# A change to a kernel

A Trainium2 kernel in raw Bass. Each change is traced through the code before it is run; then its result is given, and at the end why.

## The inputs

From the reference program:

~~~python
kernel_name = 'mk_adaln_d1_jaxref_r2_58bae6'
_drawn_inputs = setup_inputs
def setup_inputs(seed: int=0):
    np.random.seed(seed)
    _w = jnp.asarray
    def _L0_attn_setup():
        import jax, jax.numpy as jnp
        import numpy as np
        B, T, D, H = (4, 512, 512, 16)
        key = jax.random.key(seed)
        ks = jax.random.split(key, 7)
        x = jax.random.normal(ks[0], (B, T, D), dtype=jnp.float32)
        scale = 0.02
        Wq = jax.random.normal(ks[1], (D, D), dtype=jnp.float32) * scale
        Wk = jax.random.normal(ks[2], (D, D), dtype=jnp.float32) * scale
        Wv = jax.random.normal(ks[3], (D, D), dtype=jnp.float32) * scale
        bq = jax.random.normal(ks[4], (D,), dtype=jnp.float32) * scale
        bk = jax.random.normal(ks[5], (D,), dtype=jnp.float32) * scale
        bv = jax.random.normal(ks[6], (D,), dtype=jnp.float32) * scale
        temperature = jnp.ones((H, 1, 1), dtype=jnp.float32)
        return {'x': x, 'Wq': Wq, 'bq': bq, 'Wk': Wk, 'bk': bk, 'Wv': Wv, 'bv': bv, 'temperature': temperature}
    _L0_attn_in = _L0_attn_setup()
    def _L0_ffn_setup():
        import jax, jax.numpy as jnp
        import numpy as np
        CAPACITY_FACTOR = 0.5
        key = jax.random.key(seed)
        ks = jax.random.split(key, 5)
        B, S, D, F = (4, 2048, 512, 2048)
        scale_in = 1.0 / np.sqrt(D)
        scale_ff = 1.0 / np.sqrt(F)
        return {'hidden_states': jax.random.normal(ks[0], (B, S, D), dtype=jnp.float32), 'w_router': jax.random.normal(ks[1], (D,), dtype=jnp.float32) * scale_in, 'W1': jax.random.normal(ks[2], (D, F), dtype=jnp.float32) * scale_in, 'b1': jnp.zeros((F,), dtype=jnp.float32), 'W2': jax.random.normal(ks[3], (F, D), dtype=jnp.float32) * scale_ff, 'b2': jnp.zeros((D,), dtype=jnp.float32)}
    _L0_ffn_in = _L0_ffn_setup()
    _L0_c = _w((lambda *s: np.random.randn(*s).astype(np.float32) * 0.05)(8, 512))
    _L0_wmod = _w((lambda *s: np.random.randn(*s).astype(np.float32) * 0.05)(512, 6 * 512) * 512 ** (-0.5))
    _d = {'L0_attn_x': _L0_attn_in['x'], 'L0_attn_Wq': _L0_attn_in['Wq'], 'L0_attn_bq': _L0_attn_in['bq'], 'L0_attn_Wk': _L0_attn_in['Wk'], 'L0_attn_bk': _L0_attn_in['bk'], 'L0_attn_Wv': _L0_attn_in['Wv'], 'L0_attn_bv': _L0_attn_in['bv'], 'L0_attn_temperature': _L0_attn_in['temperature'], 'L0_ffn_w_router': _L0_ffn_in['w_router'], 'L0_ffn_W1': _L0_ffn_in['W1'], 'L0_ffn_b1': _L0_ffn_in['b1'], 'L0_ffn_W2': _L0_ffn_in['W2'], 'L0_ffn_b2': _L0_ffn_in['b2'], 'L0_c': _L0_c, 'L0_wmod': _L0_wmod}
    _x0 = _d['L0_attn_x']
    _d['L0_attn_x'] = jax.random.normal(jax.random.fold_in(jax.random.key(seed), 1), (8, 1024, 512), dtype=_x0.dtype)
    del _x0
    return _d
def setup_inputs(seed=0):
    import zlib
    import numpy as np
    out = dict(_drawn_inputs(seed))
    spreads = {'L0_attn_temperature': (1.0, 0.6), 'L0_ffn_b1': (0.0, 0.8), 'L0_ffn_b2': (0.0, 0.711)}
    factors = {'L0_attn_Wq': 6.634,
     'L0_attn_bq': 8.0,
     'L0_attn_Wk': 7.442,
     'L0_attn_bk': 8.0,
     'L0_attn_Wv': 7.631,
     'L0_attn_bv': 8.0}
    for name, (base, spread) in spreads.items():
        noise = np.random.default_rng([zlib.crc32(name.encode()), seed]).standard_normal(out[name].shape)
        drawn = base * np.exp(spread * noise) if base else spread * noise
        out[name] = jnp.asarray(drawn.astype(out[name].dtype))
    for name, factor in factors.items():
        out[name] = (out[name] * factor).astype(out[name].dtype)
    return out
~~~

## The kernel

This version passes the check below. Parts that the changes do not touch are left out, as marked.

~~~python
from contextlib import ExitStack
import concourse.bass as bass
from concourse import mybir
P = 128
B, T, D = 8, 1024, 512
H = 16
DH = D // H
F = 2048
KEEP = T // 2
CC = D // P
FC = F // P
HG = P // DH
TG = HG * DH * 2
SUBS = 2
PAIRS = SUBS * (T // P)
GB = T // TG
NG = B * GB
NQ = T // P
WS = 64.0
EPS = 1e-5
SLOTS = 3
PROBS = 8
BIG = 1.0e6
GATE_MIN = 0.25
TB = T // P
# ... lines 26 to 28 left out
AX = mybir.AxisListType
F32 = mybir.dt.float32
# ... lines 31 to 43 stand in the diff
        self.tok_i = sb("tok_i", [P, B * TB], I32)
        self.e_neg = sb("e_neg", [P, B * TB])
        self.tokens = sb("tokens", [P, B * TB, 2])
        self.tok8 = sb("tok8", [P, TB, 2])
        self.cmp_out = sb("cmp_out", [P, T], BF16)
        self.tie_out = sb("tie_out", [P, P], BF16)
        self.before = sb("before", [P, TB])
# ... lines 51 to 65 left out
    own = t * P
# ... lines 67 to 71 left out
    own = t * P
# ... lines 73 to 96 left out
def block_phases(nc, x, w_qkv, b_qkv, temperature, w_router, w_ffn, c, w_mod, out, h_rows, mod_rows, sel_rows, score_rows, r):
    scores = r.scores
# ... lines 99 to 103 left out
    x_g = x.rearrange("b (g s h d t) c -> (b g) h t d s c", g=GB, s=SUBS, h=2, t=2)
    out_g = out.rearrange("b (g s h d t) c -> (b g) h t d s c", g=GB, s=SUBS, h=2, t=2)
    h_g = h_rows.rearrange("(n s h d t) c -> n h t d s c", n=NG, s=SUBS, h=2, t=2)
    with ExitStack() as ctx:
        def sb(name, shape, dt):
            return ctx.enter_context(nc.sbuf_tensor(name, shape, dt))
        def pb(name, shape):
            return ctx.enter_context(nc.psum_tensor(name, shape, F32))
        def sem(name):
            return ctx.enter_context(nc.semaphore(name))
        W_LEN, H_LEN, S_LEN, KV_LEN = 2 * CC * D, 2 * CC * 2 * P, 2 * HG * 2 * D, 4 * D
# ... lines 115 to 119 left out
        ident = sb("ident", [P, P], F32)
        bq_col = sb("bq_col", [P, CC], F32)
        k_bias = sb("k_bias", [P, GB, D], F32)
        v_bias = sb("v_bias", [P, D], F32)
        router_row = sb("router_row", [P, D], F32)
        temp_all = sb("temp_all", [P, H], F32)
        temp_col = sb("temp_col", [P, GB], F32)
        tempw_col = sb("tempw_col", [P, GB], F32)
        mod_table = sb("mod_table", [P, B + 1, 2 * CC], F32)
        mod_now = sb("mod_now", [P, 2 * CC], F32)
# ... lines 130 to 132 left out
        xt = [room3[:, (i + 1) // 2, 2 * ((i + 1) % 2):2 * ((i + 1) % 2) + 2, :] for i in range(3)] + [sb("xt3", [P, SUBS, D], F32)]
# ... lines 134 to 140 left out
        k16, v16 = (room2[:, S_LEN + i * KV_LEN:S_LEN + (i + 1) * KV_LEN].rearrange("p (a n) -> p a n", a=2) for i in range(2))
        hT32 = room2[:, S_LEN + 2 * KV_LEN:S_LEN + 3 * KV_LEN].bitcast(F32).rearrange("p (c n) -> p c n", c=CC)
        kv32 = [room2[:, S_LEN + 3 * KV_LEN + i * 2 * D:S_LEN + 3 * KV_LEN + (i + 1) * 2 * D].bitcast(F32) for i in range(2)]
        stacks = [room2[:, 0:S_LEN].rearrange("p (k h n) -> p k h n", k=2, h=HG), sb("stacks1", [P, 2, HG, 2 * D], F16)]
        qT = [sb(f"qT{i}", [P, CC, 2 * P], F32) for i in range(2)]
        qn = sb("qn", [P, 2, 2, 2, DH], F32)
        probs = sb("probs", [P, PROBS, T], F32)
# ... lines 148 to 153 left out
        var2 = sb("var2", [P, SUBS], F32)
        nmean2 = sb("nmean2", [P, SUBS], F32)
        rstd2 = sb("rstd2", [P, SUBS], F32)
        hbuf = sb("hbuf", [P, 2, SUBS, D], F32)
        base = sb("base", [P, 2, SUBS, D], F32)
# ... lines 159 to 169 stand in the diff
        w1_16 = room1[:].rearrange("p (z c n) -> p z c n", z=2, c=CC)
        w2_16 = room2[:].rearrange("p (z f n) -> p z f n", z=2, f=FC)
# ... lines 172 to 198 left out
        s_s8 = sem("s_s8")
# ... lines 200 to 215 left out
        s_out = [sem(f"s_out{i}") for i in range(2)]
        s_c = sem("s_c")
# ... lines 218 to 224 stand in the diff
        s_modst = sem("s_modst")
        s_stk = [[[sem(f"s_stk{k}{i}{s}") for s in range(SUBS)] for i in range(2)] for k in range(2)]
# ... lines 227 to 230 left out
        s_v = sem("s_v")
        s_wsplit = sem("s_wsplit")
        s_ce = sem("s_ce")
# ... lines 234 to 247 stand in the diff
        s_agg1 = sem("s_agg1")
# ... lines 249 to 255 left out
        kv_pe = sem("kv_pe")
        kv_evac = sem("kv_evac")
        kv_bias = sem("kv_bias")
        kv_hi = sem("kv_hi")
        kv_split = sem("kv_split")
# ... lines 261 to 272 left out
        s_dot = sem("s_dot")
        s_var2 = sem("s_var2")
        s_r2 = sem("s_r2")
        s_xh2 = sem("s_xh2")
# ... lines 277 to 288 stand in the diff
        LAG = 4
        def ring_at(p, h2):
            u = 2 * p + h2
# ... lines 292 to 303 left out
        LAST = B - 1
# ... lines 305 to 313 left out
        def n_of(bb, par, per, off):
# ... lines 315 to 355 stand in the diff
                sp.wait_ge(kv_split, split_count)
                for hq in heads:
                    for blk in range(P // DH):
                        sp.dma_start(stacks[m_par][DH * blk:DH * (blk + 1), k, hq, :],
                                     src[DH * hq:DH * (hq + 1), parts[blk], :]).then_inc(s_stk[k][m_par][hq // 2], 16)
            def store_rows(n, par):
                for h2 in range(2):
                    for t in range(2):
                        at = DH * (2 * h2 + t)
# ... lines 365 to 383 stand in the diff
                with nc.allow_non_contiguous_dma(reason="number and weight of 512 tokens"):
                    sp.wait_ge(r.s_sel, n_of(bb, par, 16 * TB, 16 * TB))
# ... lines 386 to 433 left out
            sp.wait_ge(s_sc, 16 * B)
            load_scores(1)
            for j in range(4, 6):
# ... lines 437 to 443 stand in the diff
            sp.wait_ge(s_sc, 16 * (B + 1))
            def ffn(bb, par, first, last, peeled):
                sp.wait_ge(y_done, n_of(bb, par, KT, 0) + 1)
                sp.dma_start(gb_row[:, par], mod_rows[bb * 2 + par, 3].partition_broadcast(P)).then_inc(s_gb[par], 16)
# ... lines 448 to 458 left out
        def _(pe):
# ... lines 460 to 497 left out
            def products(p):
                i = p % NQ
                for h2 in range(2):
                    for half in range(2):
                        at = DH * (2 * h2 + half)
                        mm = nc.tensor.matmul(acc[at:at + DH, :], qn[:, (p // 2) % 2, p % 2, h2, :],
                                              probs[:, (2 * p + h2) % PROBS, half * D:(half + 1) * D],
                                              start=(i == 0), stop=(i == NQ - 1))
                return mm
            pe.wait_ge(s_id, 2)
            pe.wait_ge(s_c, 16)
# ... lines 509 to 554 stand in the diff
                if cc == 0:
                    pe.wait_ge(s_gh[par], bb * (16 * KT) + 16 * KT)
                for kt in range(KT):
                    mm = nc.tensor.transpose(dst[:, kt * P:(kt + 1) * P], hs[par][:, kt, cc * P:(cc + 1) * P], ident[:])
                mm.then_inc(ft_pe, 1)
            def body(b, last):
                for g in range(GB):
                    n4 = b * (GB * 4) + 4 * (g + 1)
                    n2 = b * (GB * 2) + 2 * (g + 1)
                    nxt = (g + 1) % 2
# ... lines 565 to 635 left out
            def ffn(bb, par, first, last, peeled):
# ... lines 637 to 639 left out
                for f in range(FC):
# ... lines 641 to 643 left out
                    if not last and f >= FC - CC:
                        cc, nb, npar = f - (FC - CC), bb + (par == 1), 1 - par
                        if first and cc == 1:
                            pe.wait_ge(acc_free, 2 * NG + 1)
                        if cc >= 2:
                            pe.wait_ge(ft_lo, n_of(nb, npar, CC, cc - 1))
                        transpose_kept(nb, npar, cc, aux[cc % 2])
                ff2_of(bb, par, FC - 1)
# ... lines 652 to 661 stand in the diff
                    act.wait_ge(kv_split, free)
                nc.scalar.activation(kv32[kk % 2][:], src, ACT.Identity,
                                     scale=tempw_col[:, g:g + 1] if kk < 2 else 1.0 / WS).then_inc(kv_evac, 1)
# ... lines 665 to 671 left out
            def evac_q(par, s, count, src=pj[:]):
                act.wait_ge(q_pe, count)
                for ci in range(2):
                    cc = 2 * s + ci
                    a = nc.scalar.activation(qT[par][:, cc, :], src[:, ci * 2 * P:(ci + 1) * 2 * P], ACT.Identity,
                                             bias=bq_col[:, cc:cc + 1], scale=1.0 / WS)
                a.then_inc(q_evac, 1)
            def exp_unit(b, g, p, h2, entries=1):
                u = 2 * p + h2
                act.wait_ge(max_done, unit_no(b, g, u))
                if h2 == 0:
                    act.wait_ge(pv_done, pair_no(b, g, p))
                nc.scalar.activation(probs[:, u % PROBS, :], slot(g, ring_at(p, h2)), ACT.Exp,
                                     bias=nmax[:, u % PROBS:u % PROBS + 1],
                                     accum_out=rsum[:, (u // 4) % 2, u % 4:u % 4 + 1]).then_inc(slot_free, entries)
# ... lines 687 to 696 stand in the diff
            def high_part(j):
                k = j // 2
                act.wait_ge(s_stage[j], 16)
                if j % 2 == 0:
                    dst = w1_16[:, 0, :, k * D:(k + 1) * D]
                else:
                    dst = w2_16[:, 0, 4 * k:4 * (k + 1), :]
                nc.scalar.activation(dst, stage[:, j % 2], ACT.Identity, scale=WS).then_inc(w_hi, 1)
# ... lines 705 to 707 left out
            def body(b, last):
                for g in range(GB):
                    n4 = b * (GB * 4) + 4 * (g + 1)
                    n2 = b * (GB * 2) + 2 * (g + 1)
                    end = last and g == GB - 1
                    for p in range(PAIRS):
                        exp_unit(b, g, p, 0)
                        if p < 12 and p % 3 == 2 and not end:
# ... lines 716 to 724 stand in the diff
                                    act.wait_ge(s_stk[k][1][s], stk_count(LAST, GB - 1))
# ... lines 726 to 744 left out
            def ffn(bb, par, first, last, peeled):
                for f in range(FC):
                    act.wait_ge(g_split, n_of(bb, par, FC, f + 1))
                    act.wait_ge(ff1_pe, n_of(bb, par, FC, f + 1))
                    nc.scalar.activation(g32[:, f % 2, :], ff[f % 2], ACT.Gelu_apprx_tanh, bias=b1_col[:, f:f + 1],
                                         scale=1.0 / WS).then_inc(gelu_done, 1)
# ... lines 751 to 753 left out
                        high_part(4)
# ... lines 755 to 762 stand in the diff
                        high_part(7)
# ... lines 764 to 771 left out
        def _(dve):
# ... lines 773 to 776 left out
            nc.vector.memset(r.first[:], 0.0)
# ... lines 778 to 783 stand in the diff
            nc.vector.memset(acc[:], 0.0).then_inc(acc_free, 1)
            dve.wait_ge(s_ce, 1)
            nc.vector.tensor_scalar(c_exp[:], c_exp[:], 1.0, None, ALU.add).then_inc(s_v, 1)
# ... lines 787 to 793 stand in the diff
            def stats_of_x(buf, s, loads):
                dve.wait_ge(s_x[buf], loads)
                nc.vector.bn_stats(stats1[:, s, :], xt[buf][:, s, :]).then_inc(s_bn1, 1)
            def aggregate(count):
                wait_alone(s_bn1, count * 2)
                for s in range(SUBS):
                    st = nc.vector.bn_aggr(mv1[:, s, :], stats1[:, s, :])
                st.then_inc(s_agg1, 1)
# ... lines 802 to 815 stand in the diff
                nc.vector.tensor_scalar(w16[:, 0], w_stage[k], WS, None, ALU.mult).then_inc(s_wsplit, 1)
                dve.wait_ge(s_wsplit, 2 * k + 1)
# ... lines 818 to 867 stand in the diff
                    dve.wait_ge(s_ga, b * 16 + 16)
                nc.vector.tensor_tensor(x2[g % 2][:, s, :], acc[:], rows[:, 0, :], ALU.mult).then_inc(acc_free, 1)
            def stats_of_x2(b, g, s):
                dve.wait_ge(x2_done, b * GB + g + 1)
                nc.vector.bn_stats(stats2[:, s, :], x2[(g + 1) % 2][:, s, :]).then_inc(s_bn2, 1)
# ... lines 873 to 877 left out
            def q_over_sums(b, g, quad):
# ... lines 879 to 885 left out
                at = (i // CC) * P + s * 2 * DH
                nc.vector.tensor_tensor(
                    qn[:, par], qT[g % 2][:, i % CC:i % CC + 2, at:at + 2 * DH].rearrange("p c (h j) -> p c h j", j=DH),
                    rinv[:, par, :].rearrange("p (c h) -> p c h", c=2).unsqueeze(3).broadcast_to([P, 2, 2, DH]),
                    ALU.mult).then_inc(qn_done, 1)
            dve.wait_ge(s_xhat, 2)
# ... lines 892 to 898 stand in the diff
                dve.wait_ge(s_exps, count)
                nc.vector.tensor_scalar(r.e_neg[:, part], r.e_neg[:, part], 1.0, None, ALU.add).then_inc(s_tok, 1)
                dve.wait_ge(s_tok, 2 * count)
                nc.vector.reciprocal(r.tokens[:, part, 1], r.e_neg[:, part]).then_inc(s_tok, 1)
            def low_part(j):
# ... lines 904 to 909 left out
                nc.vector.scalar_tensor_tensor(out=lo, in0=stage[:, j % 2], scalar=WS, in1=hi, op0=ALU.mult,
                                               op1=ALU.subtract).then_inc(w_lo, 1)
# ... lines 912 to 914 left out
            def kept_low(bb, par, cc, src):
# ... lines 916 to 923 stand in the diff
                if g == 0 and p in (8, 12):
                    count_before(nc, dve, r, 1 + (p - 8) // 4, only)
                if g == 0 and p in (10, 14):
# ... lines 927 to 935 stand in the diff
                if g == 2 and p == 2:
# ... lines 937 to 940 left out
            def body(b, last):
                for g in range(GB):
                    load = not (last and g >= GB - 3)
                    end = last and g == GB - 1
                    for p in range(PAIRS):
# ... lines 946 to 953 left out
                            gated(b, g, 0)
# ... lines 955 to 973 stand in the diff
                            low_part(0)
# ... lines 975 to 978 left out
            body(LAST, True)
# ... lines 980 to 992 stand in the diff
                    count_above(nc, dve, r, t, count)
                def slots_of_next():
                    find_slots(nc, dve, r, r.tokens[:, bass.ds(nb * (2 * TB) + npar * TB, TB), :], count)
                for f in range(FC):
# ... lines 997 to 999 left out
                    nc.vector.tensor_tensor(g16[:, f % 2, 1, :], g32[:, f % 2, :], g16[:, f % 2, 0, :], ALU.subtract).then_inc(g_split, 1)
# ... lines 1001 to 1068 left out
        def _(pool):
# ... lines 1070 to 1089 left out
            def wait_alone(s, count):
                pool.wait_ge(s, count)
                pool.sem_inc(s_idle, 1)
            def normed(dst, src, mv, var, nmean, rstd, s_agg, s_var, s_r, s_out, count):
# ... lines 1094 to 1099 left out
                for s in range(SUBS):
                    last = nc.gpsimd.tensor_scalar(dst[:, s, :], src[:, s, :], nmean[:, s:s + 1], rstd[:, s:s + 1], ALU.add, ALU.mult)
                last.then_inc(s_out, 1)
            def split_hT(par, count, evacuated):
                wait_alone(*evacuated)
# ... lines 1105 to 1118 stand in the diff
            normed_x(0, 1)
            split_hT(0, 1, (t_evac, 1))
# ... lines 1121 to 1130 stand in the diff
                pool.wait_ge(acc_free, b * (GB * SUBS) + g * SUBS + 2)
                nc.gpsimd.tensor_tensor(x2_b[:], x2_b[:], xt[(g + 3) % 4][:], ALU.add).then_inc(x2_done, 1)
# ... lines 1133 to 1148 left out
            def base_times(b, g):
                par = (g + 1) % 2
                times_row(base[:, par], hbuf[:, par], 3, ALU.mult, b * (3 * GB) + 3 * g + 3)
            def base_plus(b, g):
                par = (g + 1) % 2
# ... lines 1154 to 1160 stand in the diff
                    nc.gpsimd.indirect_dma_start(hs[par][:, kt, :], None, src,
                                                 bass.IndirectOffsetOnAxis(kept_i[:, par, kt:kt + 1], 0)).then_inc(s_gh[par], 16)
            def gather_base(par, src):
                for kt in range(KT):
                    nc.gpsimd.indirect_dma_start(bs[par][:, kt, :], None, src,
                                                 bass.IndirectOffsetOnAxis(kept_i[:, par, kt:kt + 1], 0)).then_inc(s_gbs[par], 16)
            def body(b, last):
                for g in range(GB):
                    n4 = b * (GB * 4) + 4 * (g + 1)
                    n3 = b * GB + g + 3
                    nxt = (g + 1) % GB
# ... lines 1172 to 1176 left out
                        normed_x((g + 2) % 4, n3)
                    behind_qn(b, g, 1)
# ... lines 1179 to 1202 stand in the diff
                    base_times(b, g)
                    if last and g == GB - 2:
                        store_kept(nc, r, sel_rows, range(TB // 4, TB // 2))
                    behind_qn(b, g, 7)
# ... lines 1207 to 1251 left out
    mod_rows = nc.dram_tensor("mod_rows", (B, 4, D), F32, kind="Internal").ap()
    sel_rows = nc.dram_tensor("sel_rows", (B * KEEP, 2), F32, kind="Internal").ap()
    score_rows = nc.dram_tensor("score_rows", (B, T), F32, kind="Internal").ap()
# ... lines 1255 to 1275 left out
~~~

## The check

Each version is built for the chip and then run in the instruction-level simulator with its race detector on. The run must end, and the outputs must be finite and agree with the reference within bounds. A version can fail by a data race, a semaphore race, a deadlock, NaN or inf, wrong values, a read of memory that it has not written, or a refusal by the build. The simulator fills memory that was never written with NaN and refuses most reads of bytes that still belong to an earlier tile.

## Change 1, to the kernel above

~~~diff
--- before.py
+++ after.py
@@ -31,13 +31,14 @@
 F16 = mybir.dt.float16
 BF16 = mybir.dt.bfloat16
 I32 = mybir.dt.int32
+AHEAD = 2 * SUBS
 class Ranks:
     def __init__(self, nc, ctx):
         def sb(name, shape, dt=F32):
             return ctx.enter_context(nc.sbuf_tensor(name, shape, dt))
         def sem(name):
             return ctx.enter_context(nc.semaphore(name))
-        self.scores = sb("scores", [P, 2 * NG + 2])
+        self.scores = sb("scores", [P, AHEAD + 2 * NG])
         self.srow = sb("srow", [P, T])
         self.s8 = sb("s8", [P, TB])
         self.earlier = sb("earlier", [P, P], BF16)
@@ -159,11 +160,11 @@
         dot_out = sb("dot_out", [P, 2, D], BF16)
         c_sb = x2[0][0:B, 0]
         c_exp = sb("c_exp", [P, CC, B], F32)
-        cT = sb("cT", [P, CC, B], F32)
-        mod_c = sb("mod_c", [P, CC, B, 4], F32)
-        sign = sb("sign", [P, CC, B], F32)
-        size = sb("size", [P, CC, B], F32)
-        mod_b = base[0:4 * B, 0, 0]
+        cT = sb("cT", [P, CC, DH], F32)
+        first_sb = sb("first_sb", [P, D // 2], F32)
+        one_row = sb("one_row", [P, 1], F32)
+        mod_b = base[:, 0, 0]
+        sign, size = hbuf[0:2 * DH, 0, 0], hbuf[0:2 * DH, 0, 1]
         acc = pb("acc", [P, D])
         sc = pb("sc", [P, SLOTS, 2 * D])
         pj = pb("pj", [P, D])
@@ -218,7 +219,8 @@
         s_bk = sem("s_bk")
         s_in = sem("s_in")
         s_w = [sem(f"s_w{i}") for i in range(3)]
-        s_wm = [sem(f"s_wm{i}") for i in range(6)]
+        s_wa = [sem(f"s_wa{i}") for i in range(CC)]
+        s_wb = [sem(f"s_wb{i}") for i in range(CC)]
         s_x = [sem(f"s_x{i}") for i in range(4)]
         s_ga = sem("s_ga")
         s_rows = sem("s_rows")
@@ -234,14 +236,17 @@
         s_ct = sem("s_ct")
         s_ctc = sem("s_ctc")
         s_mod = sem("s_mod")
-        s_modg = sem("s_modg")
+        s_modc = sem("s_modc")
         s_modv = sem("s_modv")
+        s_first = sem("s_first")
         s_zero = sem("s_zero")
         s_sc = sem("s_sc")
         s_exps = sem("s_exps")
         s_tok = sem("s_tok")
         s_temp = sem("s_temp")
         s_bias = sem("s_bias")
+        v_hi = sem("v_hi")
+        s_one = sem("s_one")
         s_table = sem("s_table")
         s_now = sem("s_now")
         s_bn1 = sem("s_bn1")
@@ -277,12 +282,12 @@
         s_hm = sem("s_hm")
         post_done = sem("post_done")
         block = ctx.enter_context(nc.Block())
-        wm_stage = [probs[:, 2 * j:2 * j + 2, :].rearrange("p a (b n) -> p (a b) n", n=D) for j in range(4)]
-        wm_stage += [stacks[1][:, j].bitcast(F32).rearrange("p a n -> p (a n)").rearrange("p (c n) -> p c n", c=CC) for j in range(2)]
+        wa_stage = stacks[1][:].rearrange("p k h n -> p (k h n)").bitcast(F32).rearrange("p (c n) -> p c n", c=CC)
+        wb_stage = [probs[:, 2 * cc:2 * cc + 2, :].rearrange("p a n -> p (a n)") for cc in range(CC)]
         w_stage = [stacks[0][:, j].bitcast(F32).rearrange("p a n -> p (a n)").rearrange("p (c n) -> p c n", c=CC) for j in range(2)]
         w_stage += [hbuf[:].rearrange("p a b n -> p (a b) n")]
         bk_stage = kv32[1]
-        MOD_ORDER = (1, 0, 2, 3, 4, 5)
+        LATE_MODS = ((2, 0), (5, 3), (4, 1), (3, 2))
         UNITS = 2 * PAIRS
         RING = UNITS + 1
         T_AT = 20
@@ -315,41 +320,36 @@
             return bb * (2 * per) + (per * par + off)
         def only(per, off):
             return off
-        mod_cols = sc[:, 0, 0:6 * CC * B].rearrange("p (j c b) -> p j c b", j=6, c=CC)
-        mod_rows_ps = sc[0:4 * B, 1, 0:D]
-        kv_first = [pj[:], sc[:, 1, 0:D], sc[:, 1, D:2 * D], acc[:]]
-        q_first = [pj[:], acc[:]]
+        first_ps = sc[:, 0, 0:D // 2]
+        first_t = sc[:, 0, D:D + 2 * P]
+        late_ps = sc[:, 1, 0:D]
+        kv_first = [pj[:], sc[:, 1, D:2 * D], sc[:, 0, 0:D], acc[:]]
+        q_first = [pj[:], sc[:, 1, D:2 * D]]
         @block.sync
         def _(sp):
             for i in range(2):
                 sp.sem_inc(s_st[i], 16)
-            sp.dma_start(c_sb[:], c).then_inc(s_c, 16)
             def load_x(i, n):
                 for h2 in range(2):
                     for t in range(2):
                         at = DH * (2 * h2 + t)
                         sp.dma_start(xt[i][at:at + DH], x_g[n, h2, t]).then_inc(s_x[i], 16)
-            def stage_mod(j):
-                m = MOD_ORDER[j]
-                sp.dma_start(wm_stage[j], w_mod[:, m * D:(m + 1) * D].rearrange("(c p) n -> p c n", p=P)).then_inc(s_wm[j], 16)
             def stage_w(k, w):
                 sp.dma_start(w_stage[k], w.rearrange("(c p) n -> p c n", p=P)).then_inc(s_w[k], 16)
-            load_x(0, 0)
-            stage_mod(0)
-            stage_mod(1)
+            for cc in range(CC):
+                sp.dma_start(wa_stage[:, cc], w_mod[cc * P:(cc + 1) * P, 0:2 * D]).then_inc(s_wa[cc], 16)
             sp.dma_start(bk_stage, bk.partition_broadcast(P)).then_inc(s_bk, 16)
             sp.dma_start(temp_all[:], temperature.rearrange("h a b -> (h a b)").partition_broadcast(P)).then_inc(s_bk, 16)
             stage_w(0, Wk)
             load_x(1, 1)
-            stage_mod(2)
             stage_w(1, Wv)
             sp.dma_start(v_bias[:], bv.partition_broadcast(P)).then_inc(s_in, 16)
             with nc.allow_non_contiguous_dma(reason="512 biases, once"):
                 sp.dma_start(bq_col[:], bq.rearrange("(c p) -> p c", p=P)).then_inc(s_in, 16)
             stage_w(2, Wq)
+            for cc in range(CC):
+                sp.dma_start(wb_stage[cc], w_mod[cc * P:(cc + 1) * P, 2 * D:6 * D]).then_inc(s_wb[cc], 16)
             load_x(2, 2)
-            for j in range(3, 6):
-                stage_mod(j)
             sp.dma_start(router_row[:], w_router.partition_broadcast(P)).then_inc(s_in, 16)
             def replicate(m_par, k, split_count, heads=range(HG)):
                 src, parts = ((k16, (0, 0, 1, 1)), (v16, (0, 1, 0, 1)))[k]
@@ -365,19 +365,19 @@
                         sp.dma_start(h_g[n, h2, t], hbuf[at:at + DH, par]).then_inc(s_st[par], 16)
                         sp.dma_start(out_g[n, h2, t], base[at:at + DH, par]).then_inc(s_st[par], 16)
             sp.wait_ge(s_wsplit, 4)
-            for heads in (range(0, HG // 2), range(HG // 2, HG)):
-                replicate(0, 0, 2, heads)
-                replicate(0, 1, 4, heads)
+            replicate(0, 0, 2)
+            replicate(0, 1, 4, range(HG // 2, HG))
             sp.wait_ge(s_modv, 1)
-            sp.dma_start(mod_rows.rearrange("b r n -> (b r) n"), mod_b).then_inc(s_modst, 16)
+            for i, (_, row) in enumerate(LATE_MODS):
+                sp.dma_start(mod_rows[:, row], mod_b[DH * i:DH * i + B]).then_inc(s_modst, 16)
             with nc.allow_non_contiguous_dma(reason="2048 biases, once"):
                 sp.dma_start(b1_col[:], b1.rearrange("(f p) -> p f", p=P)).then_inc(s_b, 16)
-            sp.wait_ge(s_modst, 16)
+            sp.wait_ge(s_modst, 4 * 16)
             def number(e):
                 return e if isinstance(e, int) else sp.snap(e)
             def store_scores(k):
                 with nc.allow_non_contiguous_dma(reason="4 byte scores, a few thousand in all"):
-                    sp.dma_start(score_rows[k].rearrange("(t p) -> p t", p=P), scores[:, bass.ds(k * TB + 2, TB)]).then_inc(s_sc, 16)
+                    sp.dma_start(score_rows[k].rearrange("(t p) -> p t", p=P), scores[:, bass.ds(k * TB + AHEAD, TB)]).then_inc(s_sc, 16)
             def load_scores(bat):
                 sp.dma_start(r.srow[:], score_rows[bat].partition_broadcast(P)).then_inc(r.s_srow, 16)
             def load_kept(bb, par):
@@ -437,7 +437,7 @@
                 load_weights(j)
             sp.wait_ge(post_done, NG + 1)
             store_rows(NG - 1, (NG - 1) % 2)
-            sp.wait_ge(s_dot, 2 * NG + 2)
+            sp.wait_ge(s_dot, 2 * NG + 3)
             store_scores(B - 1)
             for j in range(6, 8):
                 load_weights(j)
@@ -509,46 +509,52 @@
             for cc in range(CC):
                 mm = nc.tensor.transpose(pj[:, cc * B:(cc + 1) * B], c_sb[:, cc * P:(cc + 1) * P], ident[0:B, 0:B])
             mm.then_inc(s_ct, 1)
-            def modulate(j):
-                pe.wait_ge(s_wm[j], 16)
-                for cc in range(CC):
-                    for ci in range(CC):
-                        mm = nc.tensor.matmul(mod_cols[:, j, cc], wm_stage[j][:, ci, cc * P:(cc + 1) * P], cT[:, ci, :],
-                                              start=(ci == 0), stop=(ci == CC - 1))
+            def first_modulation(cc):
+                pe.wait_ge(s_wa[cc], 16)
+                for i in range(4):
+                    mm = nc.tensor.matmul(first_ps[DH * i:DH * (i + 1), :], cT[:, cc, :], wa_stage[:, cc, i * (D // 2):(i + 1) * (D // 2)],
+                                          start=(cc == 0), stop=(cc == CC - 1))
+                mm.then_inc(s_mod, 1)
+            def late_modulation(cc):
+                pe.wait_ge(s_wb[cc], 16)
+                for i, (j, _) in enumerate(LATE_MODS):
+                    mm = nc.tensor.matmul(late_ps[DH * i:DH * (i + 1), :], cT[:, cc, :], wb_stage[cc][:, (j - 2) * D:(j - 1) * D],
+                                          start=(cc == 0), stop=(cc == CC - 1))
                 mm.then_inc(s_mod, 1)
             def keys_or_values(kk):
                 if kk % 2 == 0:
                     pe.wait_ge(s_wsplit, 2 + kk)
                 whole(kv_slice(0, kk, kv_first[kk]))
             pe.wait_ge(s_ctc, 1)
-            modulate(0)
-            modulate(1)
+            for cc in range(CC):
+                first_modulation(cc)
+            pe.wait_ge(s_first, 1)
+            for k in range(2):
+                mm = nc.tensor.transpose(first_t[:, k * P:(k + 1) * P], first_sb[:, k * P:(k + 1) * P], ident[:])
+            mm.then_inc(s_ct, 1)
             pe.wait_ge(s_xhat, 1)
             transposes(sc[:, 2, :])
             pe.wait_ge(s_ht, 1)
             keys_or_values(0)
             keys_or_values(1)
-            pe.wait_ge(s_table, 1)
-            modulate(2)
+            late_modulation(0)
             keys_or_values(2)
+            late_modulation(1)
             pe.wait_ge(acc_free, 1)
             keys_or_values(3)
+            late_modulation(2)
             pe.wait_ge(t_evac, 1)
             pe.wait_ge(s_xhat, 2)
             transposes(sc[:, 2, :])
-            for j in range(3, 6):
-                modulate(j)
+            late_modulation(3)
             pe.wait_ge(kv_evac, 4)
             pe.wait_ge(s_wsplit, 6)
             whole(q_slice(0, 0, q_first[0]))
-            pe.wait_ge(s_v, 10)
-            for cc in range(CC):
-                mm = nc.tensor.transpose(mod_rows_ps[:, cc * P:(cc + 1) * P], mod_c[:, cc].rearrange("p b r -> p (b r)"), ident[:])
-            mm.then_inc(s_ct, 1)
             whole(q_slice(0, 1, q_first[1]))
+            pe.wait_ge(s_table, 1)
+            pe.wait_ge(s_modc, 1)
             pe.wait_ge(q_evac, 2)
             pe.wait_ge(t_evac, 2)
-            pe.wait_ge(s_modv, 1)
             pe.wait_ge(qn_done, 1)
             products(NQ)
             def transpose_kept(bb, par, cc, dst):
@@ -652,10 +658,22 @@
             batches(pe, ffn)
         @block.scalar
         def _(act):
+            act.dma_start(c_sb, c).then_inc(s_c, 16)
+            for h2 in range(2):
+                for t in range(2):
+                    at = DH * (2 * h2 + t)
+                    act.dma_start(xt[0][at:at + DH], x_g[0, h2, t]).then_inc(s_x[0], 16)
             act.wait_ge(s_const, 1)
             nc.scalar.activation(warm[:], warm[:], ACT.Exp).then_inc(slot_free, SLOTS)
             act.wait_ge(s_ct, 1)
             nc.scalar.activation(c_exp[:], pj[:, 0:CC * B].rearrange("p (c b) -> p c b", c=CC), ACT.Exp, scale=-1.0).then_inc(s_ce, 1)
+            act.wait_ge(s_bk, 2 * 16)
+            for hq in range(HG):
+                part = slice(DH * hq, DH * (hq + 1))
+                a = nc.scalar.activation(temp_col[part], temp_all[part].rearrange("p (g q) -> p q g", q=HG)[:, hq], ACT.Identity)
+            a.then_inc(s_temp, 1)
+            act.wait_ge(s_mod, CC)
+            nc.scalar.activation(first_sb[:], first_ps, ACT.Identity).then_inc(s_first, 1)
             def evac_kv(g, kk, count, free, src=pj[:]):
                 act.wait_ge(kv_pe, count)
                 if free is not None:
@@ -687,10 +705,18 @@
             act.wait_ge(s_now, 1)
             evac_t(sc[:, 2, :], 1).then_inc(t_evac, 1)
             act.wait_ge(s_bias, 2)
-            for kk in range(4):
-                evac_kv(0, kk, kk + 1, kk - 1 if kk >= 2 else None, kv_first[kk])
+            for kk in range(2):
+                evac_kv(0, kk, kk + 1, None, kv_first[kk])
             act.wait_ge(s_ht, 1)
             evac_t(sc[:, 2, :], 2).then_inc(t_evac, 1)
+            act.wait_ge(s_mod, 2 * CC)
+            act.wait_ge(s_one, 2)
+            nc.scalar.activation(mod_b, late_ps, ACT.Identity, bias=one_row[:, 0:1]).then_inc(s_modc, 1)
+            act.wait_ge(kv_split, 4)
+            for hq in range(HG // 2):
+                for blk in range(P // DH):
+                    act.dma_start(stacks[0][DH * blk:DH * (blk + 1), 1, hq, :],
+                                  v16[DH * hq:DH * (hq + 1), blk % 2, :]).then_inc(s_stk[1][0][hq // 2], 16)
             act.wait_ge(s_in, 3 * 16)
             for i in range(2):
                 evac_q(0, i, i + 1, q_first[i])
@@ -716,9 +742,9 @@
                             evac_kv((g + 1) % GB, p // 3, n4 + p // 3 + 1, n4 + p // 3 - 1)
                         if (p == 13 or p == 15) and not end:
                             evac_q((g + 1) % 2, (p - 13) // 2, n2 + (p - 13) // 2 + 1)
-                        if last and g == 1 and p == 0:
-                            act.wait_ge(s_dot, 2 * (NG - 3))
-                            nc.scalar.activation(r.e_neg[:, 0:LAST * TB], scores[:, 2:2 + LAST * TB], ACT.Exp, scale=-1.0).then_inc(s_exps, 1)
+                        if last and g == 1 and p == 2:
+                            act.wait_ge(s_dot, 2 * (NG - 3) + 1)
+                            nc.scalar.activation(r.e_neg[:, 0:LAST * TB], scores[:, AHEAD:AHEAD + LAST * TB], ACT.Exp, scale=-1.0).then_inc(s_exps, 1)
                         if end and p == 3:
                             for k in range(2):
                                 for s in range(SUBS):
@@ -755,8 +781,8 @@
                     if first and f == 5:
                         high_part(5)
                     if first and f == 6:
-                        act.wait_ge(s_dot, 2 * NG + 2)
-                        nc.scalar.activation(r.e_neg[:, LAST * TB:], scores[:, 2 + LAST * TB:], ACT.Exp, scale=-1.0).then_inc(s_exps, 1)
+                        act.wait_ge(s_dot, 2 * NG + 3)
+                        nc.scalar.activation(r.e_neg[:, LAST * TB:], scores[:, AHEAD + LAST * TB:], ACT.Exp, scale=-1.0).then_inc(s_exps, 1)
                     if first and f == 7:
                         high_part(6)
                     if first and f == 9:
@@ -778,6 +804,10 @@
             dve.sem_inc(acc_out, 1)
             dve.sem_inc(y_done, 1)
             dve.sem_inc(g_split, 2)
+            nc.vector.memset(cT[:], 0.0)
+            nc.vector.memset(one_row[:], 0.0).then_inc(s_one, 1)
+            dve.wait_ge(s_one, 1)
+            nc.vector.memset(one_row[2 * DH:3 * DH], 1.0).then_inc(s_one, 1)
             nc.vector.memset(rsum[:], 1.0)
             nc.vector.memset(qT[1][:], 0.0)
             nc.vector.memset(qn[:], 0.0).then_inc(qn_done, 1)
@@ -787,7 +817,7 @@
             dve.wait_ge(s_v, 1)
             nc.vector.reciprocal(c_exp[:], c_exp[:]).then_inc(s_v, 1)
             dve.wait_ge(s_v, 2)
-            nc.vector.tensor_tensor(cT[:], pj[:, 0:CC * B].rearrange("p (c b) -> p c b", c=CC), c_exp[:], ALU.mult).then_inc(s_ctc, 1)
+            nc.vector.tensor_tensor(cT[:, :, 0:B], pj[:, 0:CC * B].rearrange("p (c b) -> p c b", c=CC), c_exp[:], ALU.mult).then_inc(s_ctc, 1)
             def wait_alone(s, count):
                 dve.wait_ge(s, count)
                 dve.sem_inc(s_idle, 1)
@@ -802,14 +832,24 @@
             for s in range(SUBS):
                 stats_of_x(0, s, 64)
             aggregate(1)
-            dve.wait_ge(s_mod, 2)
-            for j, add in ((0, 1.0), (1, 0.0)):
-                last = nc.vector.tensor_scalar(mod_now[:, j * CC:(j + 1) * CC], mod_cols[:, j, :, 0], add, None, ALU.add)
+            dve.wait_ge(s_temp, 1)
+            nc.vector.tensor_scalar(tempw_col[:], temp_col[:], 1.0 / WS, None, ALU.mult).then_inc(s_bias, 1)
+            for g in range(GB):
+                last = nc.vector.tensor_scalar(k_bias[:, g, :], bk_stage, temp_col[:, g:g + 1], None, ALU.mult)
+            last.then_inc(s_bias, 1)
+            dve.wait_ge(s_ct, 2)
+            cols = first_t.rearrange("p (k m h r) -> p m h k r", k=2, m=2, h=2)
+            for m, add in ((1, 1.0), (0, 0.0)):
+                now = mod_now[:, (1 - m) * CC:(2 - m) * CC].rearrange("p (h k) -> p h k", h=2)
+                last = nc.vector.tensor_scalar(now, cols[:, m, :, :, 0], add, None, ALU.add)
             last.then_inc(s_now, 1)
-            for j, add in ((0, 1.0), (1, 0.0)):
-                part = slice(j * CC, (j + 1) * CC)
-                nc.vector.tensor_scalar(mod_table[:, B, part], mod_cols[:, j, :, B - 1], add, None, ALU.add)
-                last = nc.vector.tensor_scalar(mod_table[:, 0:B, part].rearrange("p b c -> p c b"), mod_cols[:, j], add, None, ALU.add)
+            for m, add in ((1, 1.0), (0, 0.0)):
+                part = slice((1 - m) * CC, (2 - m) * CC)
+                after = mod_table[:, B, part].rearrange("p (h k) -> p h k", h=2)
+                nc.vector.tensor_scalar(after, cols[:, m, :, :, B - 1], add, None, ALU.add)
+                for h in range(2):
+                    table = mod_table[:, 0:B, (1 - m) * CC + 2 * h:(1 - m) * CC + 2 * h + 2].rearrange("p b k -> p k b")
+                    last = nc.vector.tensor_scalar(table, cols[:, m, h, :, 0:B], add, None, ALU.add)
             last.then_inc(s_table, 1)
             def split_w(k, w16):
                 dve.wait_ge(s_w[k], 16)
@@ -818,50 +858,42 @@
                 nc.vector.scalar_tensor_tensor(out=w16[:, 1], in0=w_stage[k], scalar=WS, in1=w16[:, 0],
                                                op0=ALU.mult, op1=ALU.subtract).then_inc(s_wsplit, 1)
             split_w(0, wk16)
-            dve.wait_ge(s_bk, 2 * 16)
-            for hq in range(HG):
-                part = slice(DH * hq, DH * (hq + 1))
-                last = nc.vector.tensor_copy(temp_col[part], temp_all[part].rearrange("p (g q) -> p q g", q=HG)[:, hq])
-            last.then_inc(s_temp, 1)
-            dve.wait_ge(s_temp, 1)
-            nc.vector.tensor_scalar(tempw_col[:], temp_col[:], 1.0 / WS, None, ALU.mult).then_inc(s_bias, 1)
-            for g in range(GB):
-                last = nc.vector.tensor_scalar(k_bias[:, g, :], bk_stage, temp_col[:, g:g + 1], None, ALU.mult)
-            last.then_inc(s_bias, 1)
             dve.wait_ge(s_xhat, 1)
             for s in range(SUBS):
                 stats_of_x(1, s, 64)
             aggregate(2)
             split_w(1, wv16)
             split_w(2, wq16)
+            dve.wait_ge(s_in, 3 * 16)
+            for kk in (2, 3):
+                dve.wait_ge(kv_split, kk - 1)
+                dve.wait_ge(kv_pe, kk + 1)
+                nc.vector.scalar_tensor_tensor(out=kv32[kk % 2], in0=kv_first[kk], scalar=1.0 / WS, in1=v_bias[:],
+                                               op0=ALU.mult, op1=ALU.add).then_inc(kv_evac, 1)
+                dve.wait_ge(kv_evac, kk + 1)
+                part = v16[:, :, (kk - 2) * D:(kk - 1) * D]
+                nc.vector.tensor_copy(part[:, 0], kv32[kk % 2]).then_inc(v_hi, 1)
+                dve.wait_ge(v_hi, kk - 1)
+                dve.wait_ge(kv_split, kk)
+                nc.vector.tensor_tensor(part[:, 1], kv32[kk % 2], part[:, 0], ALU.subtract).then_inc(kv_split, 1)
             def row_max(b, g, p, h2):
                 u = 2 * p + h2
                 dve.wait_ge(score_pe, unit_no(b, g, u))
                 nc.vector.tensor_reduce(nmax[:, u % PROBS:u % PROBS + 1], slot(g, ring_at(p, h2)), AX.X, ALU.max,
                                         negate=True).then_inc(max_done, 1)
-            dve.wait_ge(s_mod, 6)
-            for j, row, add in ((2, 0, 0.0), (3, 2, 0.0), (4, 1, 1.0), (5, 3, 0.0)):
-                last = nc.vector.tensor_scalar(mod_c[:, :, :, row], mod_cols[:, j], add, None, ALU.add)
-            last.then_inc(s_modg, 1)
-            dve.wait_ge(s_modg, 1)
-            v = 2
-            for row in (0, 3):
-                gate = mod_c[:, :, :, row]
-                nc.vector.tensor_scalar(sign[:], gate, 0.0, 2.0, ALU.is_ge, ALU.mult).then_inc(s_v, 1)
-                nc.vector.scalar_tensor_tensor(out=size[:], in0=gate, scalar=-1.0, in1=gate, op0=ALU.mult, op1=ALU.max).then_inc(s_v, 1)
-                dve.wait_ge(s_v, v + 2)
-                nc.vector.tensor_scalar(sign[:], sign[:], -1.0, None, ALU.add).then_inc(s_v, 1)
-                dve.wait_ge(s_v, v + 3)
-                nc.vector.scalar_tensor_tensor(out=gate, in0=size[:], scalar=GATE_MIN, in1=sign[:],
-                                               op0=ALU.max, op1=ALU.mult).then_inc(s_v, 1)
-                dve.wait_ge(s_v, v + 4)
-                v += 4
-            dve.wait_ge(s_ct, 2)
-            nc.vector.tensor_copy(mod_b, mod_rows_ps).then_inc(s_modv, 1)
+            dve.wait_ge(s_modc, 1)
+            gates = mod_b[0:2 * DH]
+            nc.vector.tensor_scalar(sign, gates, 0.0, 2.0, ALU.is_ge, ALU.mult).then_inc(s_v, 1)
+            nc.vector.scalar_tensor_tensor(out=size, in0=gates, scalar=-1.0, in1=gates, op0=ALU.mult, op1=ALU.max).then_inc(s_v, 1)
+            dve.wait_ge(s_v, 4)
+            nc.vector.tensor_scalar(sign, sign, -1.0, None, ALU.add).then_inc(s_v, 1)
+            dve.wait_ge(s_v, 5)
+            nc.vector.scalar_tensor_tensor(out=gates, in0=size, scalar=GATE_MIN, in1=sign,
+                                           op0=ALU.max, op1=ALU.mult).then_inc(s_modv, 1)
             def dot_router(s, b, g):
                 nc.vector.scalar_tensor_tensor(out=dot_out[:, s], in0=hbuf[:, (g + 1) % 2, s, :], scalar=1.0, in1=router_row[:],
                                                op0=ALU.mult, op1=ALU.mult,
-                                               accum_out=scores[:, bass.ds(b * (2 * GB) + 2 * g + s, 1)]).then_inc(s_dot, 1)
+                                               accum_out=scores[:, bass.ds(b * (2 * GB) + 2 * g + s + SUBS, 1)]).then_inc(s_dot, 1)
             def gated(b, g, s):
                 dve.wait_ge(pv_done, pair_no(b, g, s * NQ + NQ - 1) + LAG)
                 if g == 0 and s == 0:
@@ -892,7 +924,6 @@
             for s in range(SUBS):
                 stats_of_x(2, s, 64)
             aggregate(3)
-            dve.wait_ge(s_in, 3 * 16)
             dve.wait_ge(r.s_const, 2)
             nc.vector.tensor_copy(r.tokens[:, :, 0], r.tok_i[:]).then_inc(s_tok, 1)
             def weights(part, count):
@@ -916,8 +947,8 @@
                 dve.wait_ge(ft_hi, n_of(bb, par, CC, cc + 1))
                 nc.vector.tensor_tensor(fT16[par][1][:, cc, :], src, fT16[par][0][:, cc, :], ALU.subtract).then_inc(ft_lo, 1)
             def rank_first(g, p):
-                if g == 0 and p == 7:
-                    nc.vector.tensor_copy(r.s8[:], scores[:, 2:2 + TB]).then_inc(s_s8, 1)
+                if g == 0 and p == 6:
+                    nc.vector.tensor_copy(r.s8[:], scores[:, AHEAD:AHEAD + TB]).then_inc(s_s8, 1)
                     dve.wait_ge(s_s8, 1)
                     dve.wait_ge(r.s_srow, 16)
                     count_above(nc, dve, r, 0, only)
@@ -927,9 +958,9 @@
                     count_above(nc, dve, r, 1 + (p - 10) // 4, only)
                 if g == 1 and p in (0, 4, 8, 12):
                     count_before(nc, dve, r, 3 + p // 4, only)
-                if g == 1 and p in (2, 7, 10, 14):
+                if g == 1 and p in (2, 6, 10, 14):
                     count_above(nc, dve, r, 3 + p // 4, only)
-                if g == 1 and p == 1:
+                if g == 1 and p == 5:
                     weights(slice(0, LAST * TB), 1)
                 if g == 2 and p == 0:
                     count_before(nc, dve, r, 7, only)
@@ -955,19 +986,21 @@
                         row_max(b, g, p, 1)
                         if p % 2 == 0:
                             q_over_sums(b, g - (p == 0), (p // 2 - 1) % (PAIRS // 2))
-                        if p == 5 or p == 6:
-                            stats_of_x2(b, g, p - 5)
-                        if p == 6:
+                        if p == 1:
+                            dot_router(1, b, g - 1)
+                        if p == 5 or p == 7:
+                            stats_of_x2(b, g, (p - 5) // 2)
+                        if p == 7:
                             aggregate2(b, g)
-                        if (p == 9 or p == 11) and load:
+                        if (p == 9 or p == 13) and load:
                             if p == 9:
                                 dve.wait_ge(s_xhat, b * GB + g + 3)
-                            stats_of_x((g + 3) % 4, (p - 9) // 2, b * 64 + 64 * ((g + 3) // 4 + 1))
-                        if p == 11 and load:
+                            stats_of_x((g + 3) % 4, (p - 9) // 4, b * 64 + 64 * ((g + 3) // 4 + 1))
+                        if p == 14 and load:
                             aggregate(b * GB + g + 4)
-                        if p == 13 or p == 15:
+                        if p == 15:
                             dve.wait_ge(s_hm, b * (3 * GB) + 3 * g + 2)
-                            dot_router((p - 13) // 2, b, g)
+                            dot_router(0, b, g)
                         if last:
                             rank_first(g, p)
                         if end and p == 7:
@@ -980,13 +1013,14 @@
             q_over_sums(B, -1, PAIRS // 2 - 1)
             low_part(1)
             gated(B, -1, 1)
+            dot_router(1, B, -1)
             def ffn(bb, par, first, last, peeled):
                 nb, npar = bb + (par == 1), 1 - par
                 def count(per, off):
                     return n_of(nb, npar, per, off)
                 def count_tile(t):
                     if t == 0:
-                        nc.vector.tensor_copy(r.s8[:], scores[:, bass.ds(nb * (2 * TB) + npar * TB + 2, TB)]).then_inc(s_s8, 1)
+                        nc.vector.tensor_copy(r.s8[:], scores[:, bass.ds(nb * (2 * TB) + npar * TB + AHEAD, TB)]).then_inc(s_s8, 1)
                         dve.wait_ge(s_s8, count(1, 1))
                         dve.wait_ge(r.s_srow, count(16, 16))
                     count_before(nc, dve, r, t, count)
@@ -1105,14 +1139,14 @@
                 nc.gpsimd.tensor_scalar(hT16[par][:, 0], hT32[:], 1.0, 1.0, ALU.mult, ALU.mult).then_inc(s_hi, 1)
                 pool.wait_ge(s_hi, count)
                 nc.gpsimd.tensor_tensor(hT16[par][:, 1], hT32[:], hT16[par][:, 0], ALU.subtract).then_inc(s_ht, 1)
-            def split_kv(g, kk, count):
+            def split_kv(g, kk, count, own):
                 dst = (k16, v16)[kk // 2][:, :, (kk % 2) * D:(kk % 2 + 1) * D]
                 row = k_bias[:, g, :] if kk < 2 else v_bias[:]
                 pool.wait_ge(kv_evac, count)
                 nc.gpsimd.tensor_tensor(kv32[kk % 2][:], kv32[kk % 2][:], row, ALU.add).then_inc(kv_bias, 1)
-                wait_alone(kv_bias, count)
+                wait_alone(kv_bias, own)
                 nc.gpsimd.tensor_scalar(dst[:, 0], kv32[kk % 2][:], 1.0, 1.0, ALU.mult, ALU.mult).then_inc(kv_hi, 1)
-                pool.wait_ge(kv_hi, count)
+                pool.wait_ge(kv_hi, own)
                 nc.gpsimd.tensor_tensor(dst[:, 1], kv32[kk % 2][:], dst[:, 0], ALU.subtract).then_inc(kv_split, 1)
             def normed_x(i, count):
                 normed(xhat, xt[i], mv1, var1, nmean1, rstd1, s_agg1, s_var1, s_r1, s_xhat, count)
@@ -1121,10 +1155,8 @@
             pool.wait_ge(t_pe, 1)
             normed_x(1, 2)
             pool.wait_ge(s_bias, 2)
-            for kk in range(4):
-                if kk == 2:
-                    pool.wait_ge(s_in, 3 * 16)
-                split_kv(0, kk, kk + 1)
+            for kk in range(2):
+                split_kv(0, kk, kk + 1, kk + 1)
             split_hT(1, 2, (t_evac, 2))
             def residual(b, g):
                 x2_b = x2[(g + 1) % 2]
@@ -1154,7 +1186,7 @@
                 nc.gpsimd.tensor_tensor(base[:, par], base[:, par], x2[par][:], ALU.add).then_inc(post_done, 1)
             def behind_qn(b, g, j):
                 wait_alone(qn_done, b * (GB * PAIRS // 2) + g * (PAIRS // 2) + j + 2)
-            pool.wait_ge(s_modst, 16)
+            pool.wait_ge(s_modst, 4 * 16)
             def gather_h(bb, par, src):
                 wait_alone(s_ids, n_of(bb, par, 1, 1))
                 for kt in range(KT):
@@ -1179,24 +1211,24 @@
                     if end:
                         gather_h(0, 0, h_rows[0:T])
                     else:
-                        split_kv(nxt, 0, n4 + 1)
+                        split_kv(nxt, 0, n4 + 1, n4 + -1)
                     behind_qn(b, g, 2)
                     residual(b, g)
+                    behind_qn(b, g, 3)
                     if not end:
-                        split_kv(nxt, 1, n4 + 2)
-                    behind_qn(b, g, 3)
+                        split_kv(nxt, 1, n4 + 2, n4 + 0)
                     normed_before(b, g)
                     if last and g == GB - 2:
                         wait_alone(r.s_slot, 1)
                         store_kept(nc, r, sel_rows, range(0, TB // 4))
                     behind_qn(b, g, 4)
                     if not end:
-                        split_kv(nxt, 2, n4 + 3)
+                        split_kv(nxt, 2, n4 + 3, n4 + 1)
                     h_times(b, g)
                     behind_qn(b, g, 5)
                     h_plus(b, g)
                     if not end:
-                        split_kv(nxt, 3, n4 + 4)
+                        split_kv(nxt, 3, n4 + 4, n4 + 2)
                     behind_qn(b, g, 6)
                     if prep:
                         split_hT(g % 2, n3, (slot_free, freed(b, g, T_AT) + SLOTS))
~~~

### Trace

1. Hunks, in order.
 - `scores` widens from 66 to 68 columns, and `AHEAD = 4`.
 - `cT` becomes [P, 4, 32]. `first_sb` and `one_row` are new. `mod_b` moves to `base[:,0,0]`, and `sign`/`size` move to `hbuf[0:64,0,...]`.
 - `s_wm`, `s_modg` go; `s_wa`, `s_wb`, `s_modc`, `s_first`, `v_hi`, `s_one` arrive.
 - Staging becomes `wa_stage` in `stacks[1]` and `wb_stage` in `probs`.
 - PSUM views: `first_ps`, `first_t`, `late_ps`, `kv_first`, `q_first`.
 - SP: new load order, `replicate` cut, four stores of `mod_rows`.
 - PE: `first_modulation`, `late_modulation`.
 - ACT: its own DMAs, the temperature copies, `first_sb`, `mod_b`, only two evacuations.
 - DVE: new table code, evacuation of kk 2 and 3, gates on rows, moved `dot_router`.
 - Pool: `split_kv` takes `own`, and only kk 0, 1 run in the prologue.

2. First modulation, shapes. HG = 4, so `stacks[1]` holds 2*4*1024 = 8192 f16 = 4096 f32, viewed as 4 x 1024. `wa_stage[:, cc]` takes 1024 columns, which fits `0:2*D`. Each matmul has M = 32 and N = 256, into quadrant i. The Trainium skill makes zero regions per bank and quadrant, so four groups open at once in one bank are independent. Column block i holds modulation i//2, half i%2. After the two transposes, `"p (k m h r) -> p m h k r"` is 2*2*2*32 = 256, and chunk 2h+k lands at `(h k)`. m = 1 goes to the first part with +1.0, as the old order (1, 0) did. This agrees.

3. Are the padding columns of `cT` initialised? `nc.vector.memset(cT[:], 0.0)` is earlier on DVE, and DVE waits on `s_one` from the next memset before the `tensor_tensor` on `[:, :, 0:B]`. `s_ctc` then releases PE. All four quadrants of `first_ps` and `late_ps` are finite.

4. Late modulation. `wb_stage[cc]` is [P, 2048], column block j-2. LATE_MODS places j = 2, 5 in rows 0 to 63 (the gates), 4 in 64 to 95, 3 in 96 to 127. `one_row[64:96]` is 1.0, which is the +1 for j = 4; ACT waits `s_one` 2. The gates cover rows 0 to 63. DRAM rows 0, 3, 1, 2 match the old table. `s_modst` totals 64, matched by both `4 * 16` waits.

5. PSUM reuse. `kv_first[2]` lies on the bank of `first_ps`; PE passes `pe.wait_ge(s_first, 1)` first. `first_t` is the other bank of slot 0, read by DVE until `s_table`, which PE waits on before the body. `late_ps` is released by `s_modc`. `q_first[1]` shares the bank of `kv_first[1]`, and `pe.wait_ge(kv_evac, 4)` stands before it. With four increments in the prologue, 4 means all of them.

6. SBUF reuse. `sign`/`size` overwrite the Wq staging in `hbuf` after `split_w(2, wq16)`, with DVE's waits for its own later `kv_evac` increments in between. `probs` is first written by exp after ACT's `s_mod` 8. ACT's DMAs into `stacks[0][:, k=1]` follow `kv_split` 4, itself behind the Wv split. In the prologue heads 0, 1 count on `s_stk[1][0][0]` from ACT and heads 2, 3 on `s_stk[1][0][1]` from SP, so those counters are not mixed there.

7. Scores. `dot_router(1, 0, -1)` writes column -2+1+2 = 1 and reads finite `hbuf`. The loop makes 64 dots and `dot_router(1, B, -1)` writes 64-2+1+2 = 65. The awaited total rises from 66 to 67 and the scores start at column 4. For seven batches the need was 58 and is now 59, matching `2 * (NG - 3) + 1`. SP's waits before the earlier `store_scores` are left out; a wait of 8k+10 there would now be one short, but that line is not printed.

8. The prologue's `kv_evac`. Before the change, ACT made all four increments in order. Now the writers are:
 - ACT: `for kk in range(2): evac_kv(0, kk, kk + 1, None, ...)`, increments 1 and 2, writing `kv32[0]` and `kv32[1]`;
 - DVE: for kk = 2, 3, `.then_inc(kv_evac, 1)`.
 Pool runs `split_kv(0, 1, 2, 2)`, whose wait is `pool.wait_ge(kv_evac, 2)`, and then adds into `kv32[1]` in place.

9. Can DVE's increment for kk = 2 come before ACT's for kk = 1? DVE's waits at kk = 2 are `kv_split` >= 1 and `kv_pe` >= 3. `kv_split` 1 is Pool's `split_kv(0, 0, ...)`, which needed only `kv_evac` 1, that is ACT's kk = 0. `kv_pe` 3 is PE's `keys_or_values(2)`. PE between keys 1 and keys 2 issues `late_modulation(0)`, which waits on `s_wb[0]`, and `s_wsplit` 4. Neither depends on ACT. Keys 2 writes slot 0, not the bank that ACT reads for kk = 1, so no printed reuse wait appears there.

10. Other routes for that order. DVE earlier waits on `s_temp`, `s_ct`, `s_xhat`, `s_w` and `s_in`; ACT's only contributions there precede its evacuations. Pool's `split_hT(1, 2, (t_evac, 2))`, which would imply ACT's kk = 1, stands after `split_kv(0, 1)`. DVE's later `dve.wait_ge(kv_evac, kk + 1)` with 3 comes after its increment. No path is found. The inner lines of `kv_slice` and `whole` are left out.

11. The consequence. Value 2 can be ACT kk=0 plus ACT kk=1, or ACT kk=0 plus DVE kk=2. In the second case Pool reads `kv32[1]` before ACT has written it. The engines run unsynchronised except for semaphores, by the Trainium skill, so a usual timing in which ACT is early gives no order. `kv_split` is guarded: DVE's `dve.wait_ge(kv_split, kk)` holds its increment behind both of Pool's. `kv_evac` has no such guard at kk = 2.

12. Remaining places. kk = 3 waits `kv_split` 2 before writing `kv32[1]`, so it follows Pool's split of kk = 1. Pool's `own` for b = g = 0 is 3, 4, 5, 6 after two prologue increments, which is consistent. The body's ACT increment of `kv_evac` follows `kv_pe` 5, behind PE's wait for 4. The `scalar_tensor_tensor` has one PSUM input and is legal. No cycle appears: Pool's first split needs `aggregate(2)`, which DVE issues before its `kv_split` wait.

13. Forecast. The one fault that the printed lines support is the mixed `kv_evac` count at Pool's wait for 2, a semaphore race met in the prologue; the same gap would be a data race on `kv32[1]`. Doubt remains over whether the detector reports it when ACT is early, and over hidden waits.

Verdict before the run: it fails with a semaphore race (chance of passing: 32 in 100).

### Result

The version failed with a semaphore race.

~~~text
SemaphoreRace: DVE (I-8287) increments semaphore 205:kv_evac from 2 to 3 and is not ordered after Pool (I-10876)'s wait for it >= 2, which can be met by Activation (I-6455) (incremented it to 2) and also by this update: on hardware the wait may pass after either.
~~~

## Trying a fix

Steps 8 to 11 found this: the message's update from 2 to 3 is DVE's kk = 2 evacuation, and the wait is Pool's `split_kv(0, 1, 2, 2)`. DVE can be made to follow that wait; Pool's second `kv_split` increment supplies this, and DVE needs it shortly afterwards anyway.

~~~diff
--- before.py
+++ after.py
@@ -867,5 +867,5 @@
             dve.wait_ge(s_in, 3 * 16)
             for kk in (2, 3):
-                dve.wait_ge(kv_split, kk - 1)
+                dve.wait_ge(kv_split, 2)
                 dve.wait_ge(kv_pe, kk + 1)
                 nc.vector.scalar_tensor_tensor(out=kv32[kk % 2], in0=kv_first[kk], scalar=1.0 / WS, in1=v_bias[:],
~~~

Pool raises `kv_split` to 2 only after its wait for `kv_evac` 2, so DVE's increment to 3 now follows that wait and both ACT increments. The value 2 depends on nothing that DVE does at kk = 2, so no cycle appears, and kk = 3 keeps its old bound. The main risk is a second fault, most likely a left-out SP wait on `s_dot` one short of the shifted dot count. Chance of passing: 77 in 100.

The patched version failed with a data race.

~~~text
RaceCondition: Single-core race (core 0)
WRITE(room2) without proper synchronization with prior op READ(room2) that updates s_stk001 to 32, but this WRITE only waited on s_stk001 >= 0. The prior op is SDMA packets on HWDGE queue of SP (qSPDynamicHW) engines 0,1,2,3,4,5,6,7,8,9,10,11,12,13,14,15 (#33 on engine 0).
Prior Instruction I-89 :  SP DMACopy out=[dt.float16@room2_set+526336:[[16384, 32], [1, 1024]]] in=[dt.float16@room2_set+1056768:[[16384, 32], [1, 1024]]] queue=qSPDynamicHW mode=Copy oob_is_err=True cce_op=AluOpType.bypass single_packet=False ant_dge_precooked=False  update:S[s_stk001]+=16
[cut]
~~~

### A second try, on top of the first

The `kv_evac` fault is gone; one that it hid shows. The prior SP copy reads `k16[64:96, 0]` for head 2, block 1, raising `s_stk[0][0][1]` to 32. The message is cut before the writer, likely Pool's `split_kv(nxt, 0, ...)` in the first body group. PE likely needs heads 2, 3 only at p = 8, while Pool is released by `behind_qn(b, g, 1)`. The old 32-row store, later on SP's rings, used 16 engines, so Pool's `s_modst` wait placed those reads before its writes. The change's four 8-row stores use 8 engines, leaving 8 rings uncovered. Pool needs the replicas' completion: 2 heads times 4 blocks times 16 is 128. Waiting beside `s_modst` keeps the split stores and covers `v16` too.

~~~diff
--- before.py
+++ after.py
@@ -1188,4 +1188,7 @@
                 wait_alone(qn_done, b * (GB * PAIRS // 2) + g * (PAIRS // 2) + j + 2)
             pool.wait_ge(s_modst, 4 * 16)
+            for k in range(2):
+                for s in range(SUBS):
+                    pool.wait_ge(s_stk[k][0][s], HG // SUBS * (P // DH) * 16)
             def gather_h(bb, par, src):
                 wait_alone(s_ids, n_of(bb, par, 1, 1))
~~~

Each prologue counter ends at 128, from SP or from ACT alone, so the waits cover every read of `k16` and `v16` before Pool writes them again. The copies need only `kv_split` 2 and 4 and ACT's earlier steps, all reached before Pool's wait, so no cycle appears. The next increments need Pool's later splits, so no semaphore race is expected. Left-out lines may still hold a miscounted `s_dot` wait. Chance of passing: 77 in 100.

The patched version passed the check.

The check confirms both mends together; the patched version was not run on a chip. The patch cures both faults but orders more than needed: `kv_split` 2 holds DVE's kk = 2 write of `kv32[0]` behind Pool's whole kk = 1 split. None of the four `s_stk` waits ran alone; PE's needs and the writer were guesses. The copies do not "need only `kv_split` 2 and 4": SP also waits `s_wsplit` 4.

## Why change 1 failed

The rule is the message's: a wait for at least a count must not be met by an increment ordered neither after the wait nor after the increments that it counted. Before the change ACT made all four prologue increments on one in-order queue.

A chip would be exposed too. Engines are ordered only by semaphores, so with ACT late Pool could add the bias to `kv32[1]` while it still holds `bk_stage`. How often that timing occurs was not run.

The second fault has its own rule. Within one ring a later packet's write comes after an earlier packet's read, and nothing is ordered across engines. By the Trainium skill's page on DMA, the slowest dimension of the access patterns sets how many engines a DMA uses. On the SP and ACT queues a wait on one DMA therefore covers earlier reads of the same queue that its issuer had not waited for only on the rings that this DMA uses.

The trace in hindsight. The forecast was right. Steps 8 to 11 decided it. One sentence of step 9 is false as written: `s_wsplit` 4 does depend on ACT, because DVE's `split_w(1, wv16)` stands after its wait on `s_temp`, which ACT increments. Step 10 makes this good, since that increment precedes ACT's evacuations, so the conclusion stands. Recounted: 59 for the seven batches, 67 in total, and `own` 3 to 6 all hold.

Step 13 names one fault, and the first try uncovered another. Step 4 matched the total of `s_modst` but not what the wait on it had covered, and step 6 followed the destinations of the `v16` copies without asking when the copies' sources, `k16` among them, are written again.

Step 13's doubt, whether the detector reports the race when ACT is early, is settled: Activation had made 2 and it still objected. Step 7's doubt about the unprinted `store_scores` waits rested on left-out lines; the patched version shows that the simulator has no complaint there. Step 10 left the inner lines of `kv_slice` and `whole` open; the message agrees that no order was hidden in them.

To carry over. When part of a counted sequence moves to another engine but keeps its semaphore, check for each wait on that count whether each increment that it does not count is ordered after the wait, or after the increments that it counts; a wait on a downstream semaphore that covers only an earlier item does not order it. When a DMA is cut into smaller ones, check also which earlier reads the wait on it had covered through its rings.
